# Move the layernorm mean subtraction from the per-chunk epilogue to a one-time centring of the features before the matmul

A Trainium2 kernel in raw Bass, reviewed for correctness before it was run.

## The reference

~~~python
import numpy as np
import jax
import jax.numpy as jnp
def _softmax(x, axis=-1):
    return jax.nn.softmax(x, axis=axis)
def _gelu(x):
    return jax.nn.gelu(x, approximate=True)
def _silu(x):
    return jax.nn.silu(x)
def _sigmoid(x):
    return jax.nn.sigmoid(x)
def _layernorm(x, axis=-1, eps=1e-05):
    m = jnp.mean(x, axis=axis, keepdims=True)
    v = jnp.var(x, axis=axis, keepdims=True)
    return (x - m) / jnp.sqrt(v + eps)
def _scatter_add(tgt, idx, src, axis=0):
    return tgt.at[idx].add(src)
def _segment_sum(src, seg, n):
    return jax.ops.segment_sum(src, seg, n)
kernel_name = 'mk_adj_resnorm_d1_adj_r2_907d80'
def setup_inputs(seed: int=0):
    np.random.seed(seed)
    _w = jnp.asarray
    def _rec_inputs():
        import jax
        import jax.numpy as jnp
        _gk = jax.random.key(seed)
        x = -0.000929 + 1 * jax.random.normal(jax.random.fold_in(_gk, 1), (8192, 64), jnp.float32)
        _w = (1.0 + jnp.arange(8192, dtype=jnp.float32)) ** (-0.5)
        _w = _w / _w.mean()
        _pij = jnp.clip(0.000244141 * _w[:, None] * _w[None, :], 0.0, 1.0)
        _a = jax.random.uniform(jax.random.fold_in(_gk, 2), (8192, 8192)) < _pij
        _a = jnp.logical_or(_a, jnp.eye(8192, dtype=bool))
        _af = _a.astype(jnp.float32)
        _af = _af * jax.random.uniform(jax.random.fold_in(_gk, 3), (8192, 8192), jnp.float32, 0.05, 1)
        adj = _af
        return (x, adj)
    x, adj = _rec_inputs()
    def _L0_gnn_setup():
        import jax, jax.numpy as jnp
        import numpy as np
        P_DROP = 0.1
        key = jax.random.key(seed)
        k1, k2, k3 = jax.random.split(key, 3)
        N, D = (8192, 64)
        x = jax.random.normal(k1, (N, D), dtype=jnp.float32)
        adj = jax.random.uniform(k2, (N, N), dtype=jnp.float32)
        u = jax.random.uniform(k3, (N, D), dtype=jnp.float32)
        return {'x': x, 'adj': adj, 'u': u}
    _L0_gnn_all = _L0_gnn_setup()
    _L0_gnn_in = {k: v for k, v in _L0_gnn_all.items() if k in ('u',)}
    del _L0_gnn_all
    return {'x': x, 'adj': adj, 'L0_gnn_u': _L0_gnn_in['u']}
def reference(x, adj, L0_gnn_u):
    import jax
    import jax.numpy as jnp
    def _L0_gnn_ref(x, adj, u):
        import jax, jax.numpy as jnp
        import numpy as np
        P_DROP = 0.1
        keep = (u >= P_DROP).astype(x.dtype)
        x_drop = x * keep / (1.0 - P_DROP)
        return jnp.matmul(adj, x_drop)
    x = _layernorm(x + _L0_gnn_ref(x, adj, L0_gnn_u), axis=-1)
    return x
_drawn_inputs = setup_inputs
def setup_inputs(seed=0):
    import zlib
    import numpy as np
    out = dict(_drawn_inputs(seed))
    spreads = {}
    factors = {}
    for name, (base, spread) in spreads.items():
        noise = np.random.default_rng([zlib.crc32(name.encode()), seed]).standard_normal(out[name].shape)
        drawn = base * np.exp(spread * noise) if base else spread * noise
        out[name] = jnp.asarray(drawn.astype(out[name].dtype))
    for name, factor in factors.items():
        out[name] = (out[name] * factor).astype(out[name].dtype)
    return out
~~~

## The kernel before

This version passed the check below.

~~~python
import concourse.bass as bass
from concourse import mybir
from contextlib import ExitStack
N = 8192
D = 64
P = 128
NB = N // P
COLS = 512
CHUNKS = N // COLS
J = COLS // P
SLOTS = 8
PB = NB // SLOTS
NARROW = 2
LAST_J = J // NARROW
LAST_COLS = LAST_J * P
LAST_PB = PB * COLS // LAST_COLS
LAST_SLOTS = NB // LAST_PB
TAIL_PARTS = (8, 4, 4)
FINAL = CHUNKS - 2 + NARROW
XQ = 4
XB = NB // XQ
P_DROP = 0.1
EPS = 1e-5
def graph_layernorm(nc, x, adj, adj_last, u, out):
    fp32 = mybir.dt.float32
    ALU = mybir.AluOpType
    ACT = mybir.ActivationFunctionType
    AX_X = mybir.AxisListType.X
    ctx = ExitStack()
    with ctx:
        def sb(name, shape):
            return ctx.enter_context(nc.sbuf_tensor(name, shape, fp32))
        def pb(name, shape):
            return ctx.enter_context(nc.psum_tensor(name, shape, fp32))
        def sem(name):
            return ctx.enter_context(nc.semaphore(name))
        pieces = [sb(f"piece{s}", [P, PB, COLS]) for s in range(SLOTS)]
        x_sb = sb("x_sb", [P, NB, D])
        u_sb = sb("u_sb", [P, NB, D])
        xdrop = sb("xdrop", [P, NB, D])
        fold = sb("fold", [P, D])
        eps = sb("eps", [P, 1])
        sums_T = sb("sums_T", [P, 2, COLS])
        y = sb("y", [P, 2, J, D])
        row_sum = sb("row_sum", [P, J])
        centered = sb("centered", [P, J, D])
        squares = sb("squares", [P, J, D])
        square_sum = sb("square_sum", [P, J])
        std = sb("std", [P, J])
        rstd = sb("rstd", [P, J])
        rows = sb("rows", [P, 2, J, D])
        acc = [pb(f"acc{i}", [P, COLS]) for i in range(2)]
        folded = [pb(f"folded{i}", [P, J, D]) for i in range(2)]
        last_parts = [(sum(TAIL_PARTS[:n]), TAIL_PARTS[n]) for n in range(len(TAIL_PARTS))]
        narrow = [piece[:, :, :].rearrange("p b i -> p (b i)").rearrange("p (b i) -> p b i", i=LAST_COLS)
                  for piece in pieces]
        part_in = [sem(f"part_in{n}") for n in range(len(TAIL_PARTS))]
        piece_in = [sem(f"piece_in{s}") for s in range(SLOTS)]
        x_in = [sem(f"x_in{q}") for q in range(XQ)]
        piece_used = sem("piece_used")
        sums_copied = sem("sums_copied")
        folded_ready = sem("folded_ready")
        y_ready = sem("y_ready")
        dropped = sem("dropped")
        fold_zero = sem("fold_zero")
        fold_half = sem("fold_half")
        fold_ready = sem("fold_ready")
        eps_ready = sem("eps_ready")
        sum_ready = sem("sum_ready")
        centered_ready = sem("centered_ready")
        squares_ready = sem("squares_ready")
        var_ready = sem("var_ready")
        std_ready = sem("std_ready")
        rstd_ready = sem("rstd_ready")
        rows_ready = sem("rows_ready")
        stored = [sem(f"stored{i}") for i in range(2)]
        block = ctx.enter_context(nc.Block())
        @block.sync
        def _(sp):
            def load(c, s):
                sp.dma_start(pieces[s][:, :, :], adj[c * SLOTS + s, :, :, :]).then_inc(piece_in[s], 16)
            for s in range(SLOTS):
                load(0, s)
            with sp.Fori(1, CHUNKS - 1) as c:
                for s in range(SLOTS):
                    sp.wait_ge(piece_used, c * SLOTS + (s + 1 - SLOTS))
                    load(c, s)
            for s in range(SLOTS):
                sp.wait_ge(piece_used, (CHUNKS - 2) * SLOTS + s + 1)
                if s < SLOTS - 1:
                    sp.dma_start(narrow[s], adj_last[s, :, :, :]).then_inc(piece_in[s], 16)
                else:
                    for n, (b, size) in enumerate(last_parts):
                        sp.dma_start(narrow[s][:, b:b + size, :],
                                     adj_last[s, :, b:b + size, :]).then_inc(part_in[n], 16)
        @block.gpsimd
        def _(pool):
            nc.gpsimd.memset(eps[:, :], EPS).then_inc(eps_ready, 1)
            nc.gpsimd.memset(fold[:, :], 0.0).then_inc(fold_zero, 1)
            pool.wait_ge(fold_zero, 1)
            nc.gpsimd.affine_select(out=fold[:, :], in_=fold[:, :], compare_op=ALU.not_equal, fill=1.0, base=0,
                                    pattern=[[-1, D]], channel_multiplier=1).then_inc(fold_half, 1)
            pool.wait_ge(fold_half, 1)
            nc.gpsimd.affine_select(out=fold[:, :], in_=fold[:, :], compare_op=ALU.not_equal, fill=1.0, base=-D,
                                    pattern=[[-1, D]], channel_multiplier=1).then_inc(fold_ready, 1)
        @block.tensor
        def _(pe):
            def products(i, piece, k0, blocks, cols):
                for b in range(blocks):
                    k = k0 + b
                    h = b % 2
                    last = nc.tensor.matmul(acc[i][D * h:D * h + D, 0:cols], xdrop[:, k, :], piece[:, b, :],
                                            start=(k < 2), stop=(k >= NB - 2))
                last.then_inc(piece_used, 1)
            def multiply(c, i, s):
                pe.wait_ge(piece_in[s], c * 16 + 16)
                products(i, pieces[s], s * PB, PB, COLS)
            def fold_rows(c, i, nj=J):
                pe.wait_ge(sums_copied, c + 1)
                for j in range(nj):
                    last = nc.tensor.matmul(folded[i][:, j, :], sums_T[:, i, j * P:j * P + P], fold[:, :],
                                            start=True, stop=True)
                last.then_inc(folded_ready, 1)
            def wide(c, i):
                multiply(c, i, 0)
                fold_rows(c - 1, 1 - i)
                for s in range(1, SLOTS):
                    multiply(c, i, s)
            for s in range(SLOTS):
                if s % (SLOTS // XQ) == 0:
                    pe.wait_ge(dropped, s // (SLOTS // XQ) + 1)
                multiply(0, 0, s)
            pe.wait_ge(fold_ready, 1)
            wide(1, 1)
            with pe.Fori(1, (CHUNKS - 2) // 2) as t:
                for i in range(2):
                    c = t * 2 + i
                    pe.wait_ge(sums_copied, c - 1)
                    wide(c, i)
            pe.wait_ge(sums_copied, CHUNKS - 3)
            wide(CHUNKS - 2, 0)
            for m in range(NARROW):
                c = CHUNKS - 1 + m
                i = c % 2
                pe.wait_ge(sums_copied, c - 1)
                for n in range(LAST_SLOTS):
                    s = m * LAST_SLOTS + n
                    if s < SLOTS - 1:
                        pe.wait_ge(piece_in[s], 16 * CHUNKS)
                        products(i, narrow[s], n * LAST_PB, LAST_PB, LAST_COLS)
                    else:
                        for part, (b, size) in enumerate(last_parts):
                            pe.wait_ge(part_in[part], 16)
                            products(i, narrow[s][:, b:b + size, :], n * LAST_PB + b, size, LAST_COLS)
                    if n == 0:
                        fold_rows(c - 1, 1 - i, nj=LAST_J if m else J)
            fold_rows(FINAL, FINAL % 2, nj=LAST_J)
        @block.scalar
        def _(act):
            for q in range(XQ):
                for dst, src in ((x_sb, x), (u_sb, u)):
                    act.dma_start(dst[:, q * XB:q * XB + XB, :], src[:, q * XB:q * XB + XB, :]).then_inc(x_in[q], 16)
            act.wait_ge(eps_ready, 1)
            def step(c, i, used, block0, again=True, nj=J):
                act.wait_ge(piece_used, used)
                if again:
                    act.wait_ge(folded_ready, c - 1)
                nc.scalar.copy(sums_T[:, i, 0:nj * P], acc[i][:, 0:nj * P]).then_inc(sums_copied, 1)
                act.wait_ge(var_ready, c + 1)
                nc.scalar.activation(std[:, 0:nj], square_sum[:, 0:nj], ACT.Sqrt, bias=eps[:, :],
                                     scale=1.0 / D).then_inc(std_ready, 1)
                act.wait_ge(rows_ready, c + 1)
                act.dma_start(out[:, bass.ds(block0, nj), :], rows[:, i, 0:nj, :]).then_inc(stored[i], 16)
            def wide(c, i, again=True):
                step(c, i, c * SLOTS + SLOTS, c * J, again)
            wide(0, 0, again=False)
            wide(1, 1, again=False)
            with act.Fori(1, (CHUNKS - 2) // 2) as t:
                for i in range(2):
                    wide(t * 2 + i, i)
            wide(CHUNKS - 2, 0)
            for m in range(NARROW):
                c = CHUNKS - 1 + m
                used = (CHUNKS - 1) * SLOTS + (m + 1) * LAST_SLOTS
                if c == FINAL:
                    used += len(TAIL_PARTS) - 1
                step(c, c % 2, used, NB - J + m * LAST_J, nj=LAST_J)
            for i in range(2):
                act.wait_ge(stored[i], 16 * ((FINAL + 2 - i) // 2))
        @block.vector
        def _(dve):
            for q in range(XQ):
                sl = slice(q * XB, q * XB + XB)
                dve.wait_ge(x_in[q], 32)
                nc.vector.scalar_tensor_tensor(out=xdrop[:, sl, :], in0=u_sb[:, sl, :], scalar=P_DROP, in1=x_sb[:, sl, :],
                                               op0=ALU.is_ge, op1=ALU.mult).then_inc(dropped, 1)
            def normalise(c, i, block0, stores=None, nj=J):
                def per_row(v):
                    return v[:, 0:nj].unsqueeze(2).to_broadcast([P, nj, D])
                dve.wait_ge(folded_ready, c + 1)
                nc.vector.scalar_tensor_tensor(out=y[:, i, 0:nj, :], in0=folded[i][:, 0:nj, :],
                                               scalar=1.0 / (1.0 - P_DROP), in1=x_sb[:, bass.ds(block0, nj), :],
                                               op0=ALU.mult, op1=ALU.add).then_inc(y_ready, 1)
                dve.wait_ge(y_ready, c + 1)
                nc.vector.reduce_sum(row_sum[:, 0:nj], y[:, i, 0:nj, :], AX_X).then_inc(sum_ready, 1)
                dve.wait_ge(sum_ready, c + 1)
                nc.vector.scalar_tensor_tensor(out=centered[:, 0:nj, :], in0=per_row(row_sum), scalar=-1.0 / D,
                                               in1=y[:, i, 0:nj, :], op0=ALU.mult, op1=ALU.add).then_inc(centered_ready, 1)
                dve.wait_ge(centered_ready, c + 1)
                nc.vector.tensor_tensor(squares[:, 0:nj, :], centered[:, 0:nj, :], centered[:, 0:nj, :],
                                        ALU.mult).then_inc(squares_ready, 1)
                dve.wait_ge(squares_ready, c + 1)
                nc.vector.reduce_sum(square_sum[:, 0:nj], squares[:, 0:nj, :], AX_X).then_inc(var_ready, 1)
                dve.wait_ge(std_ready, c + 1)
                nc.vector.reciprocal(rstd[:, 0:nj], std[:, 0:nj]).then_inc(rstd_ready, 1)
                if stores is not None:
                    dve.wait_ge(stored[i], stores)
                dve.wait_ge(rstd_ready, c + 1)
                nc.vector.tensor_tensor(rows[:, i, 0:nj, :], centered[:, 0:nj, :], per_row(rstd),
                                        ALU.mult).then_inc(rows_ready, 1)
                dve.wait_ge(rows_ready, c + 1)
            normalise(0, 0, 0)
            normalise(1, 1, J)
            with dve.Fori(1, (CHUNKS - 2) // 2) as t:
                for i in range(2):
                    c = t * 2 + i
                    normalise(c, i, c * J, stores=t * 16)
            normalise(CHUNKS - 2, 0, (CHUNKS - 2) * J, stores=16 * ((CHUNKS - 2) // 2))
            for m in range(NARROW):
                c = CHUNKS - 1 + m
                normalise(c, c % 2, NB - J + m * LAST_J, stores=16 * (c // 2), nj=LAST_J)
def kernel(x, adj, L0_gnn_u):
    import numpy as np
    import concourse.bacc as bacc
    from concourse.bass_utils import run_bass_kernel_spmd
    nc = bacc.Bacc("TRN2", target_bir_lowering=False, num_devices=1)
    fp32 = mybir.dt.float32
    a = np.asarray(adj).reshape(P, CHUNKS, J, P, SLOTS, PB)[:, :CHUNKS - 1].transpose(1, 4, 3, 5, 2, 0)
    z = np.asarray(adj).reshape(P, CHUNKS, NARROW, LAST_J, P, LAST_SLOTS, LAST_PB)[:, -1].transpose(1, 4, 3, 5, 2, 0)
    arrays = {
        "x": np.ascontiguousarray(x).reshape(P, NB, D),
        "adj": np.ascontiguousarray(a).reshape((CHUNKS - 1) * SLOTS, P, PB, COLS),
        "adj_last": np.ascontiguousarray(z).reshape(SLOTS, P, LAST_PB, LAST_COLS),
        "u": np.ascontiguousarray(L0_gnn_u).reshape(P, NB, D),
    }
    args = [nc.dram_tensor(n, v.shape, fp32, kind="ExternalInput").ap() for n, v in arrays.items()]
    out = nc.dram_tensor("out", (P, NB, D), fp32, kind="ExternalOutput").ap()
    graph_layernorm(nc, *args, out)
    r = run_bass_kernel_spmd(nc, [arrays], core_ids=[0])
    return r.results[0]["out"].reshape(N, D)
~~~

## The change

The mean over the 64 features commutes with multiplication by `adj`. Centring the masked features and the residual `x` once at the start therefore makes every `y` row zero-mean already. VectorE masks `u_sb` in place, writes the centred result to `xdrop` quarter by quarter so TensorE can start early, then centres `x_sb` in place. Each `normalise` call loses a row reduction, a subtraction and two semaphore waits, and squares and scales `y` directly.

~~~diff
--- before.py
+++ after.py
@@ -37,14 +37,13 @@
         pieces = [sb(f"piece{s}", [P, PB, COLS]) for s in range(SLOTS)]
         x_sb = sb("x_sb", [P, NB, D])
         u_sb = sb("u_sb", [P, NB, D])
         xdrop = sb("xdrop", [P, NB, D])
+        node_sum = sb("node_sum", [P, 2, NB])
         fold = sb("fold", [P, D])
         eps = sb("eps", [P, 1])
         sums_T = sb("sums_T", [P, 2, COLS])
         y = sb("y", [P, 2, J, D])
-        row_sum = sb("row_sum", [P, J])
-        centered = sb("centered", [P, J, D])
         squares = sb("squares", [P, J, D])
         square_sum = sb("square_sum", [P, J])
         std = sb("std", [P, J])
         rstd = sb("rstd", [P, J])
@@ -65,10 +64,11 @@
         fold_zero = sem("fold_zero")
         fold_half = sem("fold_half")
         fold_ready = sem("fold_ready")
         eps_ready = sem("eps_ready")
-        sum_ready = sem("sum_ready")
-        centered_ready = sem("centered_ready")
+        masked = sem("masked")
+        node_sum_ready = sem("node_sum_ready")
+        x_centred = sem("x_centred")
         squares_ready = sem("squares_ready")
         var_ready = sem("var_ready")
         std_ready = sem("std_ready")
         rstd_ready = sem("rstd_ready")
@@ -188,36 +188,47 @@
             for i in range(2):
                 act.wait_ge(stored[i], 16 * ((FINAL + 2 - i) // 2))
         @block.vector
         def _(dve):
+            def quarter(q):
+                return slice(q * XB, q * XB + XB)
+            def centre(out, in_, q, which, ready):
+                n = which * XQ + q + 1
+                nc.vector.reduce_sum(node_sum[:, which, quarter(q)], in_[:, quarter(q), :],
+                                     AX_X).then_inc(node_sum_ready, 1)
+                dve.wait_ge(node_sum_ready, n)
+                sums = node_sum[:, which, quarter(q)].unsqueeze(2).to_broadcast([P, XB, D])
+                nc.vector.scalar_tensor_tensor(out=out[:, quarter(q), :], in0=sums, scalar=-1.0 / D,
+                                               in1=in_[:, quarter(q), :], op0=ALU.mult,
+                                               op1=ALU.add).then_inc(ready, 1)
             for q in range(XQ):
-                sl = slice(q * XB, q * XB + XB)
                 dve.wait_ge(x_in[q], 32)
-                nc.vector.scalar_tensor_tensor(out=xdrop[:, sl, :], in0=u_sb[:, sl, :], scalar=P_DROP, in1=x_sb[:, sl, :],
-                                               op0=ALU.is_ge, op1=ALU.mult).then_inc(dropped, 1)
+                nc.vector.scalar_tensor_tensor(out=u_sb[:, quarter(q), :], in0=u_sb[:, quarter(q), :], scalar=P_DROP,
+                                               in1=x_sb[:, quarter(q), :], op0=ALU.is_ge,
+                                               op1=ALU.mult).then_inc(masked, 1)
+                dve.wait_ge(masked, q + 1)
+                centre(xdrop, u_sb, q, 0, dropped)
+            for q in range(XQ):
+                centre(x_sb, x_sb, q, 1, x_centred)
+            dve.wait_ge(x_centred, XQ)
             def normalise(c, i, block0, stores=None, nj=J):
                 def per_row(v):
                     return v[:, 0:nj].unsqueeze(2).to_broadcast([P, nj, D])
                 dve.wait_ge(folded_ready, c + 1)
                 nc.vector.scalar_tensor_tensor(out=y[:, i, 0:nj, :], in0=folded[i][:, 0:nj, :],
                                                scalar=1.0 / (1.0 - P_DROP), in1=x_sb[:, bass.ds(block0, nj), :],
                                                op0=ALU.mult, op1=ALU.add).then_inc(y_ready, 1)
                 dve.wait_ge(y_ready, c + 1)
-                nc.vector.reduce_sum(row_sum[:, 0:nj], y[:, i, 0:nj, :], AX_X).then_inc(sum_ready, 1)
-                dve.wait_ge(sum_ready, c + 1)
-                nc.vector.scalar_tensor_tensor(out=centered[:, 0:nj, :], in0=per_row(row_sum), scalar=-1.0 / D,
-                                               in1=y[:, i, 0:nj, :], op0=ALU.mult, op1=ALU.add).then_inc(centered_ready, 1)
-                dve.wait_ge(centered_ready, c + 1)
-                nc.vector.tensor_tensor(squares[:, 0:nj, :], centered[:, 0:nj, :], centered[:, 0:nj, :],
+                nc.vector.tensor_tensor(squares[:, 0:nj, :], y[:, i, 0:nj, :], y[:, i, 0:nj, :],
                                         ALU.mult).then_inc(squares_ready, 1)
                 dve.wait_ge(squares_ready, c + 1)
                 nc.vector.reduce_sum(square_sum[:, 0:nj], squares[:, 0:nj, :], AX_X).then_inc(var_ready, 1)
                 dve.wait_ge(std_ready, c + 1)
                 nc.vector.reciprocal(rstd[:, 0:nj], std[:, 0:nj]).then_inc(rstd_ready, 1)
                 if stores is not None:
                     dve.wait_ge(stored[i], stores)
                 dve.wait_ge(rstd_ready, c + 1)
-                nc.vector.tensor_tensor(rows[:, i, 0:nj, :], centered[:, 0:nj, :], per_row(rstd),
+                nc.vector.tensor_tensor(rows[:, i, 0:nj, :], y[:, i, 0:nj, :], per_row(rstd),
                                         ALU.mult).then_inc(rows_ready, 1)
                 dve.wait_ge(rows_ready, c + 1)
             normalise(0, 0, 0)
             normalise(1, 1, J)
~~~

## The check

The check is the build for the chip, then a run in the instruction-level simulator with its race detector on. The run must end, and the outputs must be finite and agree with the reference within bounds. The ways it can end:

A. it passes
B. a data race: two accesses to the same memory (SBUF, PSUM or DRAM) that nothing orders, a PSUM bank conflict among them
C. a semaphore race: a wait that different increments can meet, or an increment or clear that is not ordered with a wait and can change what the wait sees
D. deadlock or hang: instructions wait on each other for ever, whether the build finds the cycle, the simulator stops, or the run times out
E. NaN or inf turns up in an output or on the way
F. wrong values: finite, but they differ from the reference by more than the check allows
G. a read of memory that was never written or still holds another tile's data, or an access out of bounds
H. the build refuses the kernel: no space, an operand or instruction that the hardware rules do not allow, or a check of the builder such as low-precision accumulation
I. the chip stops the program with an error

## The review, before the run

**Algebra.** The output before normalisation is `adj @ m / 0.9 + x`, where `m` is the masked x. Its feature mean is `adj @ mean(m) / 0.9 + mean(x)`. Centring `m` and `x` separately removes exactly that. The sum includes the dropped zeros and divides by D = 64, as it should. `scale=1.0 / D` in the Sqrt still gives the population variance. What remains of the mean is fp32 rounding, while row variance is of order one or more. Everything stays fp32.

**Startup on VectorE, in the order of risk.**
- `u_sb` is loaded by DMA, and `dve.wait_ge(x_in[q], 32)` covers both 16-increments for the quarter. The mask overwrites it in place with an identical access pattern, element for element. `dve.wait_ge(masked, q + 1)` then orders the write before the row sum. The Vector engine page of the Trainium skill says same-engine read-after-write needs such a semaphore, and it is present.
- `node_sum` is written by `reduce_sum` and read by the broadcast operand after `dve.wait_ge(node_sum_ready, n)`. `n` runs 1..4 with `which=0` and 5..8 with `which=1`, matching eight increments in program order. The two halves use different rows, so nothing is rewritten.
- `x_sb` is read by the mask and later overwritten by `centre(x_sb, x_sb, q, 1, x_centred)`. All four masks have completed by `masked` = 4. The row sum of the same quarter completes before the in-place write, and all loads finished in the first loop. `dve.wait_ge(x_centred, XQ)` precedes every read in `normalise`. No other engine reads `x_sb`.
- `xdrop` is written once per quarter. Quarter q holds blocks 16q..16q+15, which are slots 2q and 2q+1. TensorE waits for `dropped` at q + 1 before slot 2q. Four increments meet waits 1..4, as before.

**`normalise`.**
- `y[:, i]` now lives until the last multiply of its trip. Its next writer is trip c + 2, after `dve.wait_ge(rows_ready, c + 1)`, so two slots suffice.
- `squares` is overwritten only after its reader finished: `var_ready` leads to ScalarE, then to `std_ready`, on which VectorE waits.
- `square_sum`, `std` and `rstd` keep their old chain. `y_ready`, `squares_ready`, `var_ready`, `std_ready`, `rstd_ready` and `rows_ready` each still get one increment per trip.
- `sum_ready`, `centered_ready`, `row_sum` and `centered` have no remaining users.

**PSUM.** `fold_rows(c)` waits for `sums_copied` c + 1. ScalarE issues that copy only after the previous step's wait for `rows_ready` = c, so VectorE has finished reading `folded` for c − 1. This holds even if the two 1 KiB `folded` tensors share a bank. `acc` reuse still waits on `sums_copied`, and `sums_T` reuse on `folded_ready`.

**Deadlock.** The extra work before `normalise(0, 0, 0)` needs only loads and VectorE's own semaphores. TensorE needs only the first loop. No cycle appears.

**Shapes and space.** `node_sum[:, which, quarter(q)]` is [128, 16]; `unsqueeze(2).to_broadcast([P, XB, D])` matches [128, 16, 64]. The removed code used the same zero-step operand form. The parameter `out` in `centre` shadows the DRAM tensor only locally. `node_sum` takes 512 bytes per partition, less than the 1040 removed. Operands start at partition 0, so no quadrant mismatch arises.

**Uninitialised reads.** Both halves of `node_sum` are written before use. The narrow trips write and read the same `0:nj` ranges of `y`, `squares` and `square_sum`.

**Least trusted place.** The in-place centring of `x_sb` deserves the least trust, because it destroys data the mask needs. The split into two loops with the `masked` waits closes it.

A 94%, B 2%, C 1%, D 0.5%, E 0.3%, F 1%, G 0.2%, H 0.8%, I 0.2%

Forecast: A

## The result

The version passed the check.

## Which parts matter

Each of these was run through the same check:

- the change without its part at lines 192 to 196 (from `for q in range(XQ):`) of the kernel before: gave wrong values ("output 0 (8192, 64): relative error 1.269e-01 (under 2e-2 is asked for); farthest at (2016, 22): -1.7021416425704956 for -2.4974417686462402")

## Why

**The numbers.** The reference subtracts the feature mean of `adj @ m / 0.9 + x`, where `m` is the masked x. Multiplying by `adj` mixes rows and never features, so that mean equals `adj @ mean(m) / 0.9 + mean(x)`. Centring `m` into `xdrop` and `x_sb` into itself removes both terms, so `y` has zero mean up to fp32 rounding. The factor `-1.0 / D` is -1/64, which fp32 holds exactly. The sum runs over all 64 entries, dropped zeros included, as the algebra needs.

**What the partial run decides.** That run kept the old mask loop, so neither operand was centred, while `normalise` had already lost its own subtraction. It gave finite wrong values, with a relative error of 1.269e-01. This fits an estimate: the mean of 64 independent features has about 1/8 = 0.125 of one feature's spread. So the start-up centring carries the whole mean removal, and the check is sharp enough to notice its absence. Leaving out only one of the two `centre` passes was not run.

**`x_sb`, read and then overwritten.** The mask reads `x_sb`, and `centre(x_sb, x_sb, q, 1, x_centred)` later replaces it. `dve.wait_ge(masked, q + 1)` means each quarter's mask has finished before its centring is issued. `dve.wait_ge(x_centred, XQ)` then stands before the first `normalise`. Centring x ahead of the mask would give `keep * (x - mean)`, whose centred form differs from the one needed; the values would be off, by an amount not measured (not run).

**`u_sb`, masked in place.** Output and `in0` name the same elements in the same order. The row sum that follows is held by the `masked` wait. The Trainium skill's Vector engine page reports that back-to-back instructions on that engine do not make a read after a write safe without a semaphore, so this wait is needed.

**`node_sum`.** One semaphore serves both passes, so the threshold must go on counting: `n = which * XQ + q + 1` gives 1 to 4, then 5 to 8. Each wait follows its own increment and precedes the next one. With `q + 1` in the second pass, the count would already stand at 4 or more. The wait would hold nothing, and the centring could read sums still being written (not run).

**`xdrop`.** `dropped` now rides on the centring instruction, once per quarter. TensorE's `pe.wait_ge(dropped, s // (SLOTS // XQ) + 1)` asks for 1 to 4 at slots 0, 2, 4 and 6. Left on the mask, the increment would release TensorE before `xdrop` was written (not run).

**`normalise`.** `y[:, i]` now serves both the squares and the final multiply. Trip c ends with `dve.wait_ge(rows_ready, c + 1)`, so its readers have finished before any later trip writes. `squares` is free for the next trip because VectorE has waited on `std_ready`, which follows ScalarE's wait on `var_ready`. Both removed semaphores lost their increments and their waits together, so no wait is left without a source.

**Not settled.** The pass covers all these waits together; the partial run dropped the start-up waits along with their instructions, and no run removes a wait alone. The rounding left in the mean was not measured, and no timing is shown.

## On a chip

A simulator pass does not measure a chip's fp32 matmul and Sqrt rounding, or any gain in time; nothing shown settles these. The new same-engine reads after writes have the semaphores that the Trainium skill's Vector engine page calls for. Their SBUF inputs all start at partition 0 in the code, so the hang that page describes for inputs in different quadrants does not apply.

## The review in hindsight

The forecast of a pass was right. The deciding step was the algebra, "Centring `m` and `x` separately removes exactly that", joined to the count that `node_sum_ready` thresholds run 1..4 and then 5..8. The pass and the partial run together support the first: with the centring the values agreed, and without it they were wrong.

One sentence credits more than is needed. The review says "The split into two loops with the `masked` waits closes it" about `x_sb`. The wait alone does that: quarters are disjoint, and `dve.wait_ge(masked, q + 1)` already precedes any centring of quarter q. The split puts all four `xdrop` quarters ahead of the `x_sb` work, so TensorE's first products need not wait for the latter. This does not affect the forecast.

## What to carry to other kernels

When a per-row reduction is moved across a matmul, write out the linear identity and check that every additive term, the residual included, gets its share. Here, leaving out the moved centring while the epilogue had already dropped it gave finite wrong values. When work becomes a chain of same-engine steps on VectorE, check that each read after a write has an explicit drain or a semaphore wait whose threshold cannot be met by earlier increments.
